# Two-layer masked-attention stack in raw Bass: new PSUM bank assignment for the value products, with the matching PE waits, and an earlier softmax reciprocal on the Vector engine

A Trainium2 kernel in raw Bass, reviewed for correctness before it was run.

## The reference

~~~python
import numpy as np
import jax
import jax.numpy as jnp
def _softmax(x, axis=-1):
    return jax.nn.softmax(x, axis=axis)
def _gelu(x):
    return jax.nn.gelu(x, approximate=True)
def _silu(x):
    return jax.nn.silu(x)
def _sigmoid(x):
    return jax.nn.sigmoid(x)
def _layernorm(x, axis=-1, eps=1e-05):
    m = jnp.mean(x, axis=axis, keepdims=True)
    v = jnp.var(x, axis=axis, keepdims=True)
    return (x - m) / jnp.sqrt(v + eps)
def _scatter_add(tgt, idx, src, axis=0):
    return tgt.at[idx].add(src)
def _segment_sum(src, seg, n):
    return jax.ops.segment_sum(src, seg, n)
kernel_name = 'mk_adj_preln_d2_adj_r2_e9e8a5'
def setup_inputs(seed: int=0):
    np.random.seed(seed)
    _w = jnp.asarray
    def _rec_inputs():
        import jax
        import jax.numpy as jnp
        _gk = jax.random.key(seed)
        x = 7.34e-05 + 1 * jax.random.normal(jax.random.fold_in(_gk, 1), (64, 128, 256), jnp.float32)
        _a = jax.random.bernoulli(jax.random.fold_in(_gk, 2), 0.0625, (128, 128))
        _a = jnp.logical_or(_a, jnp.swapaxes(_a, -1, -2))
        _a = jnp.logical_or(_a, jnp.eye(128, dtype=bool))
        _af = _a.astype(jnp.float32)
        adj = _af
        return (x, adj)
    x, adj = _rec_inputs()
    def _L0_gnn_setup():
        import jax, jax.numpy as jnp
        import numpy as np
        B, N, D, H = (16, 1025, 256, 8)
        LN_EPS = 1e-05
        def _make_mask(key, n):
            n_proto = n - 1
            adj = jax.random.bernoulli(key, 0.03, (n_proto, n_proto)).astype(jnp.float32)
            adj = jnp.clip(adj + adj.T + jnp.eye(n_proto, dtype=jnp.float32), 0.0, 1.0)
            mask = jnp.zeros((n, n), dtype=jnp.float32)
            mask = mask.at[0, :].set(1.0).at[:, 0].set(1.0)
            mask = mask.at[1:, 1:].set(adj)
            return mask
        key = jax.random.key(seed)
        ks = jax.random.split(key, 7)
        s = 1.0 / np.sqrt(D)
        return {'x': jax.random.normal(ks[0], (B, N, D), dtype=jnp.float32), 'w_qkv': jax.random.uniform(ks[1], (D, 3 * D), dtype=jnp.float32, minval=-s, maxval=s), 'w_proj': jax.random.uniform(ks[2], (D, D), dtype=jnp.float32, minval=-s, maxval=s), 'b_proj': jnp.zeros((D,), dtype=jnp.float32), 'ln_gamma': jnp.ones((D,), dtype=jnp.float32), 'ln_beta': jnp.zeros((D,), dtype=jnp.float32), 'attn_mask': _make_mask(ks[3], N)}
    _L0_gnn_all = _L0_gnn_setup()
    _L0_gnn_in = {k: v for k, v in _L0_gnn_all.items() if k in ('w_qkv', 'w_proj', 'b_proj', 'ln_gamma', 'ln_beta')}
    del _L0_gnn_all
    def _L1_gnn_setup():
        import jax, jax.numpy as jnp
        import numpy as np
        B, N, D, H = (4, 1024, 256, 8)
        HD = D // H
        key = jax.random.key(seed)
        ks = jax.random.split(key, 10)
        x = jax.random.normal(ks[0], (B, N, D), dtype=jnp.float32)
        adj = (jax.random.uniform(ks[1], (N, N)) < 0.1).astype(jnp.float32)
        s = 1.0 / np.sqrt(D)
        Wq = jax.random.normal(ks[2], (D, D), dtype=jnp.float32) * s
        Wk = jax.random.normal(ks[3], (D, D), dtype=jnp.float32) * s
        Wv = jax.random.normal(ks[4], (D, D), dtype=jnp.float32) * s
        Wo = jax.random.normal(ks[5], (D, D), dtype=jnp.float32) * s
        bq = jnp.zeros((D,), jnp.float32)
        bk = jnp.zeros((D,), jnp.float32)
        bv = jnp.zeros((D,), jnp.float32)
        bo = jnp.zeros((D,), jnp.float32)
        return {'x': x, 'adj': adj, 'Wq': Wq, 'bq': bq, 'Wk': Wk, 'bk': bk, 'Wv': Wv, 'bv': bv, 'Wo': Wo, 'bo': bo}
    _L1_gnn_all = _L1_gnn_setup()
    _L1_gnn_in = {k: v for k, v in _L1_gnn_all.items() if k in ('Wq', 'bq', 'Wk', 'bk', 'Wv', 'bv', 'Wo', 'bo')}
    del _L1_gnn_all
    return {'x': x, 'adj': adj, 'L0_gnn_w_qkv': _L0_gnn_in['w_qkv'], 'L0_gnn_w_proj': _L0_gnn_in['w_proj'], 'L0_gnn_b_proj': _L0_gnn_in['b_proj'], 'L0_gnn_ln_gamma': _L0_gnn_in['ln_gamma'], 'L0_gnn_ln_beta': _L0_gnn_in['ln_beta'], 'L1_gnn_Wq': _L1_gnn_in['Wq'], 'L1_gnn_bq': _L1_gnn_in['bq'], 'L1_gnn_Wk': _L1_gnn_in['Wk'], 'L1_gnn_bk': _L1_gnn_in['bk'], 'L1_gnn_Wv': _L1_gnn_in['Wv'], 'L1_gnn_bv': _L1_gnn_in['bv'], 'L1_gnn_Wo': _L1_gnn_in['Wo'], 'L1_gnn_bo': _L1_gnn_in['bo']}
def reference(x, adj, L0_gnn_w_qkv, L0_gnn_w_proj, L0_gnn_b_proj, L0_gnn_ln_gamma, L0_gnn_ln_beta, L1_gnn_Wq, L1_gnn_bq, L1_gnn_Wk, L1_gnn_bk, L1_gnn_Wv, L1_gnn_bv, L1_gnn_Wo, L1_gnn_bo):
    import jax
    import jax.numpy as jnp
    def _L0_gnn_ref(x, w_qkv, w_proj, b_proj, ln_gamma, ln_beta, attn_mask):
        import jax, jax.numpy as jnp
        import numpy as np
        B, N, D, H = (16, 1025, 256, 8)
        LN_EPS = 1e-05
        def _make_mask(key, n):
            n_proto = n - 1
            adj = jax.random.bernoulli(key, 0.03, (n_proto, n_proto)).astype(jnp.float32)
            adj = jnp.clip(adj + adj.T + jnp.eye(n_proto, dtype=jnp.float32), 0.0, 1.0)
            mask = jnp.zeros((n, n), dtype=jnp.float32)
            mask = mask.at[0, :].set(1.0).at[:, 0].set(1.0)
            mask = mask.at[1:, 1:].set(adj)
            return mask
        b, n, d = x.shape
        hd = d // H
        scale = hd ** (-0.5)
        qkv = (x @ w_qkv).reshape(b, n, 3, H, hd).transpose(2, 0, 3, 1, 4)
        q, k, v = (qkv[0], qkv[1], qkv[2])
        attn = jnp.einsum('bhnd,bhmd->bhnm', q, k) * scale
        attn = jnp.where(attn_mask[None, None] == 0, -jnp.inf, attn)
        attn = jax.nn.softmax(attn, axis=-1)
        o = jnp.einsum('bhnm,bhmd->bhnd', attn, v).transpose(0, 2, 1, 3).reshape(b, n, d)
        o = o @ w_proj + b_proj
        mu = jnp.mean(o, axis=-1, keepdims=True)
        var = jnp.mean(jnp.square(o - mu), axis=-1, keepdims=True)
        ln = (o - mu) * jax.lax.rsqrt(var + LN_EPS) * ln_gamma + ln_beta
        return o + ln
    def _L1_gnn_ref(x, adj, Wq, bq, Wk, bk, Wv, bv, Wo, bo):
        import jax, jax.numpy as jnp
        import numpy as np
        B, N, D, H = (4, 1024, 256, 8)
        HD = D // H
        b, n, d = x.shape
        q = (x @ Wq + bq).reshape(b, n, H, HD)
        k = (x @ Wk + bk).reshape(b, n, H, HD)
        v = (x @ Wv + bv).reshape(b, n, H, HD)
        scores = jnp.einsum('bqhd,bkhd->bhqk', q, k) / jnp.sqrt(jnp.float32(HD))
        scores = scores + (1.0 - adj)[None, None, :, :] * -1000000000.0
        attn = jax.nn.softmax(scores, axis=-1)
        out = jnp.einsum('bhqk,bkhd->bqhd', attn, v).reshape(b, n, d)
        return out @ Wo + bo
    h = jnp.maximum(_layernorm(x, axis=-1), 0.0)
    x = x + _L0_gnn_ref(h, L0_gnn_w_qkv, L0_gnn_w_proj, L0_gnn_b_proj, L0_gnn_ln_gamma, L0_gnn_ln_beta, adj)
    h = jnp.maximum(_layernorm(x, axis=-1), 0.0)
    x = x + _L1_gnn_ref(h, adj, L1_gnn_Wq, L1_gnn_bq, L1_gnn_Wk, L1_gnn_bk, L1_gnn_Wv, L1_gnn_bv, L1_gnn_Wo, L1_gnn_bo)
    return x
_drawn_inputs = setup_inputs
def setup_inputs(seed=0):
    import zlib
    import numpy as np
    out = dict(_drawn_inputs(seed))
    spreads = {'L0_gnn_b_proj': (0.0, 0.1),
     'L0_gnn_ln_gamma': (1.0, 0.2),
     'L0_gnn_ln_beta': (0.0, 0.1),
     'L1_gnn_bq': (0.0, 0.8),
     'L1_gnn_bk': (0.0, 0.8),
     'L1_gnn_bv': (0.0, 0.1),
     'L1_gnn_bo': (0.0, 0.1)}
    factors = {'L1_gnn_Wq': 3.035, 'L1_gnn_Wk': 2.884}
    for name, (base, spread) in spreads.items():
        noise = np.random.default_rng([zlib.crc32(name.encode()), seed]).standard_normal(out[name].shape)
        drawn = base * np.exp(spread * noise) if base else spread * noise
        out[name] = jnp.asarray(drawn.astype(out[name].dtype))
    for name, factor in factors.items():
        out[name] = (out[name] * factor).astype(out[name].dtype)
    return out
~~~

## The kernel before

This version passed the check below.

~~~python
import concourse.bass as bass
from concourse import mybir
from contextlib import ExitStack
fp32 = mybir.dt.float32
fp32r = mybir.dt.float32r
ALU = mybir.AluOpType
ACT = mybir.ActivationFunctionType
BATCHES, TOK, D, HEADS = 64, 128, 256, 8
HD = D // HEADS
KC = D // 128
QUADS = 128 // HD
G = 4
GROUPS = BATCHES // G
UNITS = 2 * BATCHES
SLOTS = 8
LN_EPS = 1e-5
SCALE = float(HD) ** -0.5
MASKED_FIRST = 1e30
MASKED_SECOND = 1e9
UNIT_OF_SLOT = [("A", 0), ("A", 1), ("A", 2), ("B", 0), ("A", 3), ("B", 1), ("B", 2), ("B", 3)]
PIECES = [
    ([("QK", "B", 0)], [("V", "B", 0)]),
    ([("QK", "B", 1)], [("V", "B", 1)]),
    ([("QK", "B", 2), ("T", "A", 0), ("T", "A", 1)], [("QK", "B", 3)]),
    ([("V", "B", 2), ("T", "A", 2), ("T", "A", 3)], [("V", "B", 3)]),
    ([("QK", "A", 0)], [("V", "A", 0)]),
    ([("QK", "A", 1)], [("V", "A", 1), ("T", "B", 0), ("T", "B", 1)]),
    ([("QK", "A", 2)], [("V", "A", 2), ("T", "B", 2)]),
    ([("QK", "A", 3)], [("V", "A", 3), ("T", "B", 3)]),
]
NORM_ATTN_SLOTS = (2, 3, 4, 6)
X_BETA_SLOTS = (3, 4, 5, 7)
FIRST_PIECES = [("T", "A", b) for b in range(G)] + [(k, "A", i) for i in range(G) for k in ("QK", "V")]
def wait_apart(engine, semaphore, value, passed):
    engine.wait_ge(semaphore, value)
    engine.sem_inc(passed, 1)
class Pass:
    def __init__(self, g, a=True, b=True, ahead=True):
        self.g, self.a, self.b, self.ahead = g, a, b, ahead
        self.first, self.last = not b, not a
    def active(self, slot):
        return self.a if UNIT_OF_SLOT[slot][0] == "A" else self.b
    def unit(self, slot):
        before = sum(self.active(s) for s in range(slot))
        if self.first:
            return before
        if self.last:
            return UNITS - G + before
        return self.g * SLOTS - G + before
    def pieces(self, slot, half):
        out = []
        for kind, stream, i in PIECES[slot][half]:
            if stream == "A" and self.ahead:
                out.append((kind, stream, i, self.g + 1))
            if stream == "B" and kind == "T" and self.a:
                out.append((kind, stream, i, self.g))
            if stream == "B" and kind != "T" and self.b:
                out.append((kind, stream, i, self.g - 1))
        return out
    def finished(self, slot):
        if slot > 0:
            if not self.active(slot - 1):
                return None
            stream, b = UNIT_OF_SLOT[slot - 1]
            return stream, b, (self.g if stream == "A" else self.g - 1), self.unit(slot - 1)
        if isinstance(self.g, int) and self.g < 2:
            return None
        return "B", G - 1, self.g - 2, self.unit(0) - 1
HEAD_ORDER = [q + QUADS * c for q in range(QUADS) for c in range(KC)]
END = ("B", G - 1, GROUPS - 1, UNITS - 1)
def each_slot(engine, slot_of):
    for slot in range(SLOTS):
        slot_of(Pass(0, b=False), slot)
    slot_of(Pass(1), 0)
    with engine.Fori(1, GROUPS - 1) as g:
        for slot in range(1, SLOTS):
            slot_of(Pass(g), slot)
        slot_of(Pass(g + 1), 0)
    for slot in range(1, SLOTS):
        slot_of(Pass(GROUPS - 1, ahead=False), slot)
    for slot in range(SLOTS):
        slot_of(Pass(GROUPS, a=False, ahead=False), slot)
def unit_of_b(b, group):
    return (group + 1) * SLOTS - G + UNIT_OF_SLOT.index(("B", b))
def gnn_stack_kernel(nc, x, adj, w_qkv, w_proj, b_proj, ln_gamma, ln_beta,
                     Wq, bq, Wk, bk, Wv, bv, Wo, bo, out):
    ctx = ExitStack()
    with ctx:
        def sb(name, shape, dt=fp32):
            return ctx.enter_context(nc.sbuf_tensor(name, shape, dt))
        def bank(name):
            return ctx.enter_context(nc.psum_tensor(name, [128, 512], fp32))
        def sem(name):
            return ctx.enter_context(nc.semaphore(name))
        def per_stream(name):
            return {"A": sem(name + "_a"), "B": sem(name + "_b")}
        w_in = {s: sb(f"w_in_{s}", [128, KC, 3 * D]) for s in "AB"}
        w_hi = {s: sb(f"w_hi_{s}", [128, KC, 3 * D], fp32r) for s in "AB"}
        w_lo = {s: sb(f"w_lo_{s}", [128, KC, 3 * D], fp32r) for s in "AB"}
        w_out = {s: sb(f"w_out_{s}", [128, KC, D]) for s in "AB"}
        adjacency = sb("adjacency", [TOK, TOK])
        penalty = {s: sb(f"penalty_{s}", [TOK, TOK]) for s in "AB"}
        ident = sb("ident", [128, 128])
        gamma_row = sb("gamma_row", [128, D])
        beta_row = sb("beta_row", [128, D])
        bproj_row = sb("bproj_row", [128, D])
        bo_row = sb("bo_row", [128, D])
        bqk_col = sb("bqk_col", [128, 2 * KC])
        bv_col = sb("bv_col", [128, KC])
        bv_wide = sb("bv_wide", [128, KC, 128])
        eps_col = sb("eps_col", [128, G])
        power_col = sb("power_col", [128, G])
        x_in = sb("x_in", [TOK, G, D])
        x_beta = sb("x_beta", [TOK, G, D])
        normed = {s: sb(f"normed_{s}", [TOK, G, D]) for s in "AB"}
        hT_hi = {s: sb(f"hT_hi_{s}", [128, KC, G * TOK], fp32r) for s in "AB"}
        hT_lo = {s: sb(f"hT_lo_{s}", [128, KC, G * TOK], fp32r) for s in "AB"}
        qkT = {s: sb(f"qkT_{s}", [128, 2 * KC, G * TOK]) for s in "AB"}
        v = {s: sb(f"v_{s}", [TOK, G, D]) for s in "AB"}
        attn_out = sb("attn_out", [TOK, G, D])
        attn_ln = sb("attn_ln", [TOK, G, D])
        x_mid = sb("x_mid", [TOK, G, D])
        x_mid_bias = sb("x_mid_bias", [TOK, G, D])
        y = sb("y", [TOK, G, D])
        moments = {s: sb(f"moments_{s}", [TOK, G, 6]) for s in "ABO"}
        mean_var = {s: sb(f"mean_var_{s}", [TOK, G, 2]) for s in "ABO"}
        var_eps = {s: sb(f"var_eps_{s}", [TOK, G]) for s in "ABO"}
        rstd = {s: sb(f"rstd_{s}", [TOK, G]) for s in "ABO"}
        neg_scores = sb("neg_scores", [TOK, HEADS, TOK])
        neg_max = sb("neg_max", [TOK, HEADS])
        probs = sb("probs", [TOK, HEADS, TOK])
        row_sum = sb("row_sum", [TOK, HEADS])
        recip = sb("recip", [TOK, HEADS])
        recip_wide = sb("recip_wide", [TOK, HEADS, HD])
        probsT = sb("probsT", [TOK, HEADS, TOK])
        recipT = sb("recipT", [128, KC, TOK])
        oT = sb("oT", [128, KC, TOK])
        head_bank = [bank(f"head_bank{j}") for j in range(QUADS)]
        half_bank = [bank(f"half_bank{j}") for j in range(2)]
        recip_out_bank = bank("recip_out_bank")
        oT_bank = bank("oT_bank")
        scores_ps = [head_bank[h % QUADS][:, (h // QUADS) * TOK:(h // QUADS + 1) * TOK] for h in range(HEADS)]
        rT_ps, out_ps, oT_ps = recip_out_bank[:, 0:256], recip_out_bank[:, 256:512], oT_bank[:, 0:256]
        s_weights, s_rows, s_adj = sem("weights_loaded"), sem("rows_loaded"), sem("adj_loaded")
        s_load = [sem(f"x_loaded{b}") for b in range(G)]
        s_store = [sem(f"y_stored{b}") for b in range(G)]
        s_pool_const, s_dve_const, s_bias_mm = sem("pool_consts"), sem("dve_consts"), sem("bias_product")
        s_scores, s_pT, s_rT = sem("scores_done"), sem("probsT_halves_done"), sem("recipT_done")
        s_pv, s_out = sem("pv_done"), sem("out_done")
        s_T, s_V, s_QK = per_stream("hT_done"), per_stream("v_done"), per_stream("qk_done")
        s_T_hi, s_T_sb = per_stream("hT_hi_copied"), per_stream("hT_lo_copied")
        s_V_sb, s_QK_sb = per_stream("v_copied"), per_stream("qk_copied")
        s_pT_sb = [sem("probsT_low_copied"), sem("probsT_high_copied")]
        s_rT_sb, s_oT_sb, s_out_read = sem("recipT_copied"), sem("oT_scaled"), sem("out_read")
        s_passed_dve, s_passed_sp = sem("dve_waits_passed"), sem("sp_waits_passed")
        s_negmax, s_exp, s_recip = sem("masked_with_max"), sem("exp_done"), sem("recip_done")
        s_recip_wide = sem("recip_widened")
        s_moments = {s: sem(f"moments_done_{s}") for s in "ABO"}
        s_stats = {s: sem(f"stats_done_{s}") for s in "ABO"}
        s_vareps = {s: sem(f"vareps_done_{s}") for s in "ABO"}
        s_rstd = {s: sem(f"rstd_done_{s}") for s in "ABO"}
        s_norm = {s: sem(f"normed_{s}") for s in "ABO"}
        s_mid_part = sem("x_mid_parts")
        s_mid, s_mid_bias = sem("x_mid_done"), sem("x_mid_bias_done")
        s_xbeta = sem("x_beta_done")
        block = ctx.enter_context(nc.Block())
        DVE_CONSTS = 14
        @block.sync
        def _(sp):
            def load_x(b, group):
                sp.dma_start(x_in[:, b, :], x[group * G + b, :, :]).then_inc(s_load[b], 16)
            for b in range(G):
                load_x(b, 0)
            for b in range(G):
                sp.sem_inc(s_store[b], 16)
            sp.dma_start(w_in["A"][:], w_qkv.rearrange("(c p) n -> p c n", p=128)).then_inc(s_weights, 16)
            sp.dma_start(w_out["A"][:], w_proj.rearrange("(c p) n -> p c n", p=128)).then_inc(s_weights, 16)
            sp.dma_start(adjacency[:], adj).then_inc(s_adj, 16)
            for i, w in enumerate((Wq, Wk, Wv)):
                sp.dma_start(w_in["B"][:, :, i * D:(i + 1) * D],
                             w.rearrange("(c p) n -> p c n", p=128)).then_inc(s_weights, 16)
            sp.dma_start(w_out["B"][:], Wo.rearrange("(c p) n -> p c n", p=128)).then_inc(s_weights, 16)
            for t, row in ((gamma_row, ln_gamma), (beta_row, ln_beta), (bproj_row, b_proj), (bo_row, bo)):
                sp.dma_start(t[:], row.rearrange("(a n) -> a n", a=1).broadcast_to([128, D])).then_inc(s_rows, 16)
            with nc.allow_non_contiguous_dma(reason="bias columns, 256 floats each"):
                for t, col in ((bqk_col[:, 0:KC], bq), (bqk_col[:, KC:2 * KC], bk), (bv_col[:], bv)):
                    sp.dma_start(t, col.rearrange("(c p) -> p c", p=128)).then_inc(s_rows, 16)
            def store(unit):
                if unit is not None and unit[0] == "B":
                    _, b, group, n = unit
                    wait_apart(sp, s_out_read, n + 1, s_passed_sp)
                    sp.dma_start(out[group * G + b, :, :], y[:, b, :]).then_inc(s_store[b], 16)
            def slot_of(p, slot):
                if p.ahead and slot == 1:
                    for b in range(G):
                        wait_apart(sp, s_norm["A"], (p.g + 1) * G, s_passed_sp)
                        wait_apart(sp, s_xbeta, p.g * G + b + 1, s_passed_sp)
                        load_x(b, p.g + 1)
                store(p.finished(slot))
            each_slot(sp, slot_of)
            store(END)
            for b in range(G):
                sp.wait_ge(s_store[b], 16 * (GROUPS + 1))
        @block.gpsimd
        def _(pool):
            nc.gpsimd.memset(ident[:], 0.0).then_inc(s_pool_const, 1)
            nc.gpsimd.memset(eps_col[:], LN_EPS).then_inc(s_pool_const, 1)
            nc.gpsimd.memset(power_col[:], -0.5).then_inc(s_pool_const, 1)
            pool.wait_ge(s_pool_const, 3)
            nc.gpsimd.affine_select(out=ident[:], in_=ident[:], compare_op=ALU.not_equal, fill=1.0, base=0,
                                    pattern=[[-1, 128]], channel_multiplier=1).then_inc(s_pool_const, 1)
            def rstd_of(kind, b0, n, group):
                count = group * (G // n) + b0 // n + 1
                pool.wait_ge(s_stats[kind], group * G + b0 + n)
                nc.gpsimd.tensor_tensor(var_eps[kind][:, b0:b0 + n], mean_var[kind][:, b0:b0 + n, 1],
                                        eps_col[:, 0:n], ALU.add).then_inc(s_vareps[kind], 1)
                pool.wait_ge(s_vareps[kind], count)
                nc.gpsimd.tensor_tensor(rstd[kind][:, b0:b0 + n], var_eps[kind][:, b0:b0 + n],
                                        power_col[:, 0:n], ALU.pow).then_inc(s_rstd[kind], 1)
            def x_beta_of(b, group):
                pool.wait_ge(s_load[b], (group + 1) * 16)
                if not (isinstance(group, int) and group == 0):
                    pool.wait_ge(s_mid, (group - 1) * G + b + 1)
                nc.gpsimd.tensor_tensor(x_beta[:, b, :], x_in[:, b, :], beta_row[:], ALU.add).then_inc(s_xbeta, 1)
            def x_mid_of(b, group):
                done = (group * G + b) * 2
                pool.wait_ge(s_norm["O"], group * G + b + 1)
                nc.gpsimd.tensor_tensor(attn_ln[:, b, :], attn_ln[:, b, :], gamma_row[:],
                                        ALU.mult).then_inc(s_mid_part, 1)
                pool.wait_ge(s_mid_part, done + 1)
                nc.gpsimd.tensor_tensor(attn_out[:, b, :], attn_out[:, b, :], attn_ln[:, b, :],
                                        ALU.add).then_inc(s_mid_part, 1)
                pool.wait_ge(s_mid_part, done + 2)
                pool.wait_ge(s_xbeta, group * G + b + 1)
                nc.gpsimd.tensor_tensor(x_mid[:, b, :], attn_out[:, b, :], x_beta[:, b, :],
                                        ALU.add).then_inc(s_mid, 1)
            def x_mid_bias_of(b, group):
                pool.wait_ge(s_mid, group * G + b + 1)
                if not (isinstance(group, int) and group == 0):
                    pool.wait_ge(s_out_read, unit_of_b(b, group - 1) + 1)
                nc.gpsimd.tensor_tensor(x_mid_bias[:, b, :], x_mid[:, b, :], bo_row[:],
                                        ALU.add).then_inc(s_mid_bias, 1)
            pool.wait_ge(s_rows, 16 * 7)
            for b in range(0, G, 2):
                rstd_of("A", b, 2, 0)
            for b in range(G):
                x_beta_of(b, 0)
            pool.wait_ge(s_dve_const, DVE_CONSTS)
            def slot_of(p, slot):
                if p.a and 4 <= slot:
                    rstd_of("B", slot - 4, 1, p.g)
                if p.ahead and slot in (2, 3):
                    rstd_of("A", 2 * (slot - 2), 2, p.g + 1)
                if p.a and slot in NORM_ATTN_SLOTS:
                    b = NORM_ATTN_SLOTS.index(slot)
                    rstd_of("O", b, 1, p.g)
                    x_mid_of(b, p.g)
                if p.ahead and slot in X_BETA_SLOTS:
                    x_beta_of(X_BETA_SLOTS.index(slot), p.g + 1)
                if slot == 0 and p.b:
                    x_mid_bias_of(2, p.g - 1)
                if slot == 1 and p.b:
                    x_mid_bias_of(3, p.g - 1)
                if slot == 5 and p.a:
                    x_mid_bias_of(0, p.g)
                if slot == 7 and p.a:
                    x_mid_bias_of(1, p.g)
            each_slot(pool, slot_of)
        @block.tensor
        def _(pe):
            copied = {"T": s_T_sb, "V": s_V_sb, "QK": s_QK_sb}
            def transposed_h(stream, b, group, units):
                pe.wait_ge(s_norm[stream], group * G + b + 1)
                if units is not None:
                    pe.wait_ge(s_negmax, units * HEADS)
                for c in range(KC):
                    mm = nc.tensor.transpose(head_bank[b][:, c * 128:(c + 1) * 128],
                                             normed[stream][:, b, c * 128:(c + 1) * 128], ident[:])
                mm.then_inc(s_T[stream], 1)
            def parts(a_hi, a_lo, b_hi, b_lo):
                return (a_hi, b_hi), (a_hi, b_lo), (a_lo, b_hi)
            def values(stream, b, group, bank):
                pe.wait_ge(s_T_sb[stream], group * G + b + 1)
                for t, (h, w) in enumerate(parts(hT_hi[stream], hT_lo[stream], w_hi[stream], w_lo[stream])):
                    for c in range(KC):
                        mm = nc.tensor.matmul(bank[:, 0:D], h[:, c, b * TOK:(b + 1) * TOK], w[:, c, 2 * D:3 * D],
                                              start=(t == 0 and c == 0), stop=(t == 2 and c == KC - 1))
                mm.then_inc(s_V[stream], 1)
            def queries_keys(stream, m, group, bank):
                pe.wait_ge(s_T_sb[stream], (group + 1) * G)
                for t, (h, w) in enumerate(parts(hT_hi[stream], hT_lo[stream], w_hi[stream], w_lo[stream])):
                    for c in range(KC):
                        mm = nc.tensor.matmul(bank[:], w[:, c, m * 128:(m + 1) * 128], h[:, c, :],
                                              start=(t == 0 and c == 0), stop=(t == 2 and c == KC - 1))
                mm.then_inc(s_QK[stream], 1)
            def piece_copied(p, slot, half):
                for kind, stream, i, group in p.pieces(slot, half):
                    if kind != "T":
                        pe.wait_ge(copied[kind][stream], group * G + i + 1)
            def piece_before_copied(p, slot, half):
                if slot > 0:
                    piece_copied(p, slot - 1, half)
                elif p.first or p.last:
                    piece_copied_at_ends(p, half)
                else:
                    pe.wait_ge((s_QK_sb, s_V_sb)[half]["A"], (p.g + 1) * G)
            def piece_copied_at_ends(p, half):
                if p.first:
                    pe.wait_ge((s_QK_sb, s_V_sb)[half]["A"], G)
            def pieces(p, slot, half, done):
                for kind, stream, i, group in p.pieces(slot, half):
                    if kind == "T":
                        transposed_h(stream, i, group, p.unit(slot) + p.active(slot))
                        continue
                    if done is not None:
                        pe.wait_ge(s_pT_sb[half], done[3] + 1)
                    piece_before_copied(p, slot, half)
                    (values if kind == "V" else queries_keys)(stream, i, group, half_bank[half])
            def scores(stream, b, group, n, p, slot):
                if b == 0:
                    pe.wait_ge(s_QK_sb[stream], (group + 1) * G)
                if not (p.first and slot == 0):
                    pe.wait_ge(s_negmax, n * HEADS)
                if slot > 0:
                    transposes = [q for half in range(2) for q in p.pieces(slot - 1, half) if q[0] == "T"]
                    for _, last_stream, last, its_group in transposes[-1:]:
                        pe.wait_ge(s_T_sb[last_stream], its_group * G + last + 1)
                elif not p.first:
                    pe.wait_ge(s_T_sb["B"], p.g * G)
                tokens = slice(b * TOK, (b + 1) * TOK)
                for h in range(HEADS):
                    c, lanes = h // QUADS, slice(HD * (h % QUADS), HD * (h % QUADS + 1))
                    nc.tensor.matmul(scores_ps[h], qkT[stream][lanes, c, tokens],
                                     qkT[stream][lanes, KC + c, tokens],
                                     start=True, stop=True).then_inc(s_scores, 1)
            def transposed_probs(n, p, slot):
                first = p is not None and p.first and slot == 1
                for half in range(2):
                    pe.wait_ge(s_exp, n * HEADS + 4 * (half + 1))
                    if not first:
                        pe.wait_ge(s_pT_sb[half], n)
                    if p is not None:
                        piece_before_copied(p, slot, half)
                    for i in range(4):
                        mm = nc.tensor.transpose(half_bank[half][:, i * TOK:(i + 1) * TOK],
                                                 probs[:, 4 * half + i, :], ident[:])
                    mm.then_inc(s_pT, 1)
                pe.wait_ge(s_recip_wide, n + 1)
                if not first:
                    pe.wait_ge(s_out_read, n)
                for c in range(KC):
                    mm = nc.tensor.transpose(rT_ps[:, c * TOK:(c + 1) * TOK],
                                             recip_wide[:, c * QUADS:(c + 1) * QUADS, :].rearrange("p h d -> p (h d)"),
                                             ident[:])
                mm.then_inc(s_rT, 1)
            def probs_values(stream, b, group, n):
                pe.wait_ge(s_V_sb[stream], group * G + b + 1)
                for half in range(2):
                    pe.wait_ge(s_pT_sb[half], n + 1)
                    if half == 0 and not (isinstance(n, int) and n == 0):
                        pe.wait_ge(s_oT_sb, n)
                    for i in range(4 * half, 4 * half + 4):
                        h = HEAD_ORDER[i]
                        c, lanes = h // QUADS, slice(HD * (h % QUADS), HD * (h % QUADS + 1))
                        mm = nc.tensor.matmul(oT_ps[lanes, c * TOK:(c + 1) * TOK],
                                              v[stream][:, b, h * HD:(h + 1) * HD],
                                              probsT[:, i, :], start=True, stop=True, skip_group_check=True)
                mm.then_inc(s_pv, 1)
            def output(stream, n):
                pe.wait_ge(s_oT_sb, n + 1)
                pe.wait_ge(s_rT_sb, n + 1)
                for c in range(KC):
                    mm = nc.tensor.matmul(out_ps, oT[:, c, :], w_out[stream][:, c, :],
                                          start=(c == 0), stop=(c == KC - 1))
                mm.then_inc(s_out, 1)
            def slot_of(p, slot):
                done = p.finished(slot)
                if done is not None:
                    transposed_probs(done[3], p, slot)
                if p.active(slot):
                    stream, b = UNIT_OF_SLOT[slot]
                    scores(stream, b, p.g if stream == "A" else p.g - 1, p.unit(slot), p, slot)
                if done is not None:
                    probs_values(*done)
                pieces(p, slot, 0, done)
                if done is not None:
                    output(done[0], done[3])
                pieces(p, slot, 1, done)
            pe.wait_ge(s_pool_const, 4)
            pe.wait_ge(s_dve_const, DVE_CONSTS - 1)
            for c in range(KC):
                mm = nc.tensor.matmul(out_ps, bv_wide[:, c, :], w_out["B"][:, c, :], start=(c == 0), stop=(c == KC - 1))
            mm.then_inc(s_bias_mm, 1)
            pe.wait_ge(s_dve_const, DVE_CONSTS)
            for kind, stream, i in FIRST_PIECES:
                if kind == "T":
                    transposed_h(stream, i, 0, None)
                    continue
                if i > 0:
                    pe.wait_ge(copied[kind][stream], i)
                if kind == "QK":
                    queries_keys(stream, i, 0, half_bank[0])
                else:
                    values(stream, i, 0, half_bank[1])
            each_slot(pe, slot_of)
            transposed_probs(END[3], None, None)
            probs_values(*END)
            output(END[0], END[3])
        @block.scalar
        def _(act):
            def copy_piece(kind, stream, i, group, half):
                if kind == "T":
                    act.wait_ge(s_T[stream], group * G + i + 1)
                    nc.scalar.activation(hT_hi[stream][:, :, i * TOK:(i + 1) * TOK],
                                         head_bank[i][:, 0:256].rearrange("p (c t) -> p c t", c=KC),
                                         ACT.Relu).then_inc(s_T_hi[stream], 1)
                if kind == "V":
                    act.wait_ge(s_V[stream], group * G + i + 1)
                    nc.scalar.copy(v[stream][:, i, :], half_bank[half][:, 0:D]).then_inc(s_V_sb[stream], 1)
            def tail(done):
                n = done[3]
                act.wait_ge(s_pT, 2 * n + 1)
                nc.scalar.copy(probsT[:, 0:4, :].rearrange("p h t -> p (h t)"), half_bank[0][:]).then_inc(s_pT_sb[0], 1)
                act.wait_ge(s_rT, n + 1)
                nc.scalar.copy(recipT[:].rearrange("p c t -> p (c t)"), rT_ps).then_inc(s_rT_sb, 1)
            def exps(n):
                for i, h in enumerate(HEAD_ORDER):
                    act.wait_ge(s_negmax, n * HEADS + i + 1)
                    nc.scalar.activation(probs[:, i, :], neg_scores[:, i, :], ACT.Exp, scale=-1.0,
                                         bias=neg_max[:, h:h + 1], accum_out=row_sum[:, h:h + 1]).then_inc(s_exp, 1)
            def slot_of(p, slot):
                done = p.finished(slot)
                if done is not None:
                    tail(done)
                if p.active(slot):
                    exps(p.unit(slot))
                for half in range(2):
                    for q in p.pieces(slot, half):
                        copy_piece(*q, half)
            for q in FIRST_PIECES:
                copy_piece(*q, 0, 1)
            each_slot(act, slot_of)
            tail(END)
        @block.vector
        def _(dve):
            count = [0]
            def const(ins):
                count[0] += 1
                ins.then_inc(s_dve_const, 1)
                dve.wait_ge(s_dve_const, count[0])
            def stats(kind, source, b, group):
                nc.vector.bn_stats(moments[kind][:, b, :], source).then_inc(s_moments[kind], 1)
                wait_apart(dve, s_moments[kind], group * G + b + 1, s_passed_dve)
                nc.vector.bn_aggr(mean_var[kind][:, b, :], moments[kind][:, b, :]).then_inc(s_stats[kind], 1)
            def stats_in(b, group):
                dve.wait_ge(s_load[b], (group + 1) * 16)
                stats("A", x_in[:, b, :], b, group)
            def stats_mid(b, group):
                dve.wait_ge(s_mid, group * G + b + 1)
                stats("B", x_mid[:, b, :], b, group)
            def norm(kind, target, source, b, group):
                nc.vector.tensor_scalar(target[:, b, :], source[:, b, :], mean_var[kind][:, b, 0:1],
                                        rstd[kind][:, b:b + 1], ALU.subtract, ALU.mult).then_inc(s_norm[kind], 1)
            def norm_in(pair, group):
                dve.wait_ge(s_rstd["A"], group * 2 + pair + 1)
                for b in (2 * pair, 2 * pair + 1):
                    norm("A", normed["A"], x_in, b, group)
            def norm_mid(b, group):
                dve.wait_ge(s_rstd["B"], group * G + b + 1)
                norm("B", normed["B"], x_mid, b, group)
            def norm_attn(b, group):
                dve.wait_ge(s_rstd["O"], group * G + b + 1)
                norm("O", attn_ln, attn_out, b, group)
            def recip_of(n):
                dve.wait_ge(s_exp, (n + 1) * HEADS)
                nc.vector.reciprocal(recip[:], row_sum[:]).then_inc(s_recip, 1)
                dve.wait_ge(s_recip, n + 1)
                nc.vector.tensor_copy(recip_wide[:],
                                      recip[:].unsqueeze(2).to_broadcast([TOK, HEADS, HD])).then_inc(s_recip_wide, 1)
            def probsT_high(n):
                dve.wait_ge(s_pT, 2 * n + 2)
                nc.vector.tensor_copy(probsT[:, 4:8, :].rearrange("p h t -> p (h t)"),
                                      half_bank[1][:]).then_inc(s_pT_sb[1], 1)
            def mask_max(stream, n):
                for i, h in enumerate(HEAD_ORDER):
                    if h < QUADS:
                        wait_apart(dve, s_scores, n * HEADS + QUADS + h + 1, s_passed_dve)
                    nc.vector.tensor_tensor_reduce(out=neg_scores[:, i, :], in0=scores_ps[h], in1=penalty[stream][:],
                                                   scale=1.0, scalar=3e38, op0=ALU.add, op1=ALU.min,
                                                   accum_out=neg_max[:, h:h + 1]).then_inc(s_negmax, 1)
            def scale_oT(n):
                dve.wait_ge(s_pv, n + 1)
                dve.wait_ge(s_rT_sb, n + 1)
                nc.vector.tensor_tensor(oT[:].rearrange("p c t -> p (c t)"), oT_ps,
                                        recipT[:].rearrange("p c t -> p (c t)"), ALU.mult).then_inc(s_oT_sb, 1)
            def copy_qk(stream, m, group, half):
                dve.wait_ge(s_QK[stream], group * G + m + 1)
                if stream == "A":
                    nc.vector.tensor_copy(qkT[stream][:, m, :], half_bank[half][:]).then_inc(s_QK_sb[stream], 1)
                else:
                    nc.vector.tensor_scalar(qkT[stream][:, m, :], half_bank[half][:], bqk_col[:, m:m + 1], None,
                                            ALU.add).then_inc(s_QK_sb[stream], 1)
            def hT_rest(stream, b, group):
                dve.wait_ge(s_T_hi[stream], group * G + b + 1)
                tokens = slice(b * TOK, (b + 1) * TOK)
                nc.vector.scalar_tensor_tensor(
                    out=hT_lo[stream][:, :, tokens], in0=head_bank[b][:, 0:256].rearrange("p (c t) -> p c t", c=KC),
                    scalar=0.0, in1=hT_hi[stream][:, :, tokens].bitcast(fp32),
                    op0=ALU.max, op1=ALU.subtract).then_inc(s_T_sb[stream], 1)
            def read_output(done):
                stream, b, group, n = done
                dve.wait_ge(s_out, n + 1)
                if stream == "A":
                    nc.vector.tensor_tensor(attn_out[:, b, :], out_ps, bproj_row[:], ALU.add).then_inc(s_out_read, 1)
                    dve.wait_ge(s_out_read, n + 1)
                    stats("O", attn_out[:, b, :], b, group)
                else:
                    dve.wait_ge(s_mid_bias, group * G + b + 1)
                    dve.wait_ge(s_store[b], 16 * (group + 1))
                    nc.vector.tensor_tensor(y[:, b, :], out_ps, x_mid_bias[:, b, :], ALU.add).then_inc(s_out_read, 1)
            def slot_of(p, slot):
                done = p.finished(slot)
                if done is not None:
                    recip_of(done[3])
                    probsT_high(done[3])
                if p.active(slot):
                    mask_max(UNIT_OF_SLOT[slot][0], p.unit(slot))
                if done is not None:
                    scale_oT(done[3])
                if p.ahead and slot in (2, 3):
                    norm_in(slot - 2, p.g + 1)
                if p.a and slot in NORM_ATTN_SLOTS:
                    norm_attn(NORM_ATTN_SLOTS.index(slot), p.g)
                if p.a and slot >= 4:
                    norm_mid(slot - 4, p.g)
                for q in p.pieces(slot, 0):
                    if q[0] == "QK":
                        copy_qk(*q[1:], 0)
                if done is not None:
                    read_output(done)
                for q in p.pieces(slot, 1):
                    if q[0] == "QK":
                        copy_qk(*q[1:], 1)
                for half in range(2):
                    for q in p.pieces(slot, half):
                        if q[0] == "T":
                            hT_rest(*q[1:])
                if p.ahead and slot in (1, 2):
                    for b in (2 * slot - 2, 2 * slot - 1):
                        stats_in(b, p.g + 1)
                if p.a and slot in (3, 4, 5, 6):
                    stats_mid(slot - 3, p.g)
            for b in range(G):
                stats_in(b, 0)
            dve.wait_ge(s_weights, 16 * 6)
            dve.wait_ge(s_rows, 16 * 7)
            dve.wait_ge(s_adj, 16)
            for s in "AB":
                for c in range(KC):
                    const(nc.vector.tensor_scalar(w_in[s][:, c, 0:D], w_in[s][:, c, 0:D], -SCALE, None, ALU.mult))
            for s in "AB":
                const(nc.vector.tensor_copy(w_hi[s][:], w_in[s][:]))
                const(nc.vector.tensor_tensor(w_lo[s][:], w_in[s][:], w_hi[s][:].bitcast(fp32), ALU.subtract))
            const(nc.vector.tensor_scalar(bqk_col[:, 0:KC], bqk_col[:, 0:KC], -SCALE, None, ALU.mult))
            const(nc.vector.tensor_scalar(penalty["A"][:], adjacency[:], 0.0, MASKED_FIRST, ALU.is_equal, ALU.mult))
            const(nc.vector.tensor_scalar(penalty["B"][:], adjacency[:], -1.0, 1.0, ALU.mult, ALU.add))
            const(nc.vector.tensor_scalar(penalty["B"][:], penalty["B"][:], MASKED_SECOND, None, ALU.mult))
            const(nc.vector.tensor_copy(bv_wide[:], bv_col[:].unsqueeze(2).to_broadcast([128, KC, 128])))
            dve.wait_ge(s_bias_mm, 1)
            const(nc.vector.tensor_tensor(bo_row[:], out_ps, bo_row[:], ALU.add))
            assert count[0] == DVE_CONSTS
            for pair in range(2):
                norm_in(pair, 0)
            for kind, stream, i in FIRST_PIECES:
                if kind == "T":
                    hT_rest(stream, i, 0)
                if kind == "QK":
                    copy_qk(stream, i, 0, 0)
            each_slot(dve, slot_of)
            recip_of(END[3])
            probsT_high(END[3])
            scale_oT(END[3])
            read_output(END)
_INS = ["x", "adj", "L0_gnn_w_qkv", "L0_gnn_w_proj", "L0_gnn_b_proj", "L0_gnn_ln_gamma", "L0_gnn_ln_beta",
        "L1_gnn_Wq", "L1_gnn_bq", "L1_gnn_Wk", "L1_gnn_bk", "L1_gnn_Wv", "L1_gnn_bv", "L1_gnn_Wo", "L1_gnn_bo"]
def kernel(**inputs):
    import numpy as np
    import concourse.bacc as bacc
    from concourse.bass_utils import run_bass_kernel_spmd
    nc = bacc.Bacc("TRN2", target_bir_lowering=False, num_devices=1)
    arrays, args = {}, []
    for name in _INS:
        a = np.ascontiguousarray(inputs[name])
        arrays[f"in_{name}"] = a
        args.append(nc.dram_tensor(f"in_{name}", a.shape, mybir.dt.from_np(a.dtype), kind="ExternalInput").ap())
    args.append(nc.dram_tensor("out_x", (BATCHES, TOK, D), fp32, kind="ExternalOutput").ap())
    gnn_stack_kernel(nc, *args)
    return run_bass_kernel_spmd(nc, [arrays], core_ids=[0]).results[0]["out_x"]
~~~

## The change

The second-half value products move out of `half_bank[1]` into `oT_bank`, which is idle between `scale_oT` of one unit and `probs_values` of the next. The probability transposes of the upper half then no longer wait for ScalarE to copy a value product. The PE waits are rewritten per bank through `piece_bank`, and waits already made by `transposed_probs` or `probs_values` are dropped from `pieces`. The reciprocal of the row sums moves to the end of the unit's own slot, so that `recip_wide` is ready when the next slot starts.

~~~diff
--- before.py
+++ after.py
@@ -140,8 +140,10 @@
         recip_out_bank = bank("recip_out_bank")
         oT_bank = bank("oT_bank")
         scores_ps = [head_bank[h % QUADS][:, (h // QUADS) * TOK:(h // QUADS + 1) * TOK] for h in range(HEADS)]
         rT_ps, out_ps, oT_ps = recip_out_bank[:, 0:256], recip_out_bank[:, 256:512], oT_bank[:, 0:256]
+        def piece_bank(kind, half):
+            return oT_bank if (kind, half) == ("V", 1) else half_bank[half]
         s_weights, s_rows, s_adj = sem("weights_loaded"), sem("rows_loaded"), sem("adj_loaded")
         s_load = [sem(f"x_loaded{b}") for b in range(G)]
         s_store = [sem(f"y_stored{b}") for b in range(G)]
         s_pool_const, s_dve_const, s_bias_mm = sem("pool_consts"), sem("dve_consts"), sem("bias_product")
@@ -292,31 +294,30 @@
                     for c in range(KC):
                         mm = nc.tensor.matmul(bank[:], w[:, c, m * 128:(m + 1) * 128], h[:, c, :],
                                               start=(t == 0 and c == 0), stop=(t == 2 and c == KC - 1))
                 mm.then_inc(s_QK[stream], 1)
-            def piece_copied(p, slot, half):
-                for kind, stream, i, group in p.pieces(slot, half):
-                    if kind != "T":
-                        pe.wait_ge(copied[kind][stream], group * G + i + 1)
-            def piece_before_copied(p, slot, half):
+            def piece_before_copied(p, slot, bank):
                 if slot > 0:
-                    piece_copied(p, slot - 1, half)
-                elif p.first or p.last:
-                    piece_copied_at_ends(p, half)
-                else:
-                    pe.wait_ge((s_QK_sb, s_V_sb)[half]["A"], (p.g + 1) * G)
-            def piece_copied_at_ends(p, half):
-                if p.first:
-                    pe.wait_ge((s_QK_sb, s_V_sb)[half]["A"], G)
+                    for half in range(2):
+                        for kind, stream, i, group in p.pieces(slot - 1, half):
+                            if kind != "T" and piece_bank(kind, half) is bank:
+                                pe.wait_ge(copied[kind][stream], group * G + i + 1)
+                elif not p.last:
+                    if bank is half_bank[0]:
+                        pe.wait_ge(s_QK_sb["A"], (p.g + 1) * G)
+                    if bank is oT_bank:
+                        pe.wait_ge(s_V_sb["A"], (p.g + 1) * G)
             def pieces(p, slot, half, done):
                 for kind, stream, i, group in p.pieces(slot, half):
                     if kind == "T":
                         transposed_h(stream, i, group, p.unit(slot) + p.active(slot))
                         continue
-                    if done is not None:
+                    bank = piece_bank(kind, half)
+                    if done is not None and bank is not oT_bank:
                         pe.wait_ge(s_pT_sb[half], done[3] + 1)
-                    piece_before_copied(p, slot, half)
-                    (values if kind == "V" else queries_keys)(stream, i, group, half_bank[half])
+                    if done is None:
+                        piece_before_copied(p, slot, bank)
+                    (values if kind == "V" else queries_keys)(stream, i, group, bank)
             def scores(stream, b, group, n, p, slot):
                 if b == 0:
                     pe.wait_ge(s_QK_sb[stream], (group + 1) * G)
                 if not (p.first and slot == 0):
@@ -339,9 +340,9 @@
                     pe.wait_ge(s_exp, n * HEADS + 4 * (half + 1))
                     if not first:
                         pe.wait_ge(s_pT_sb[half], n)
                     if p is not None:
-                        piece_before_copied(p, slot, half)
+                        piece_before_copied(p, slot, half_bank[half])
                     for i in range(4):
                         mm = nc.tensor.transpose(half_bank[half][:, i * TOK:(i + 1) * TOK],
                                                  probs[:, 4 * half + i, :], ident[:])
                     mm.then_inc(s_pT, 1)
@@ -352,10 +353,12 @@
                     mm = nc.tensor.transpose(rT_ps[:, c * TOK:(c + 1) * TOK],
                                              recip_wide[:, c * QUADS:(c + 1) * QUADS, :].rearrange("p h d -> p (h d)"),
                                              ident[:])
                 mm.then_inc(s_rT, 1)
-            def probs_values(stream, b, group, n):
+            def probs_values(stream, b, group, n, p, slot):
                 pe.wait_ge(s_V_sb[stream], group * G + b + 1)
+                if p is not None:
+                    piece_before_copied(p, slot, oT_bank)
                 for half in range(2):
                     pe.wait_ge(s_pT_sb[half], n + 1)
                     if half == 0 and not (isinstance(n, int) and n == 0):
                         pe.wait_ge(s_oT_sb, n)
@@ -380,9 +383,9 @@
                 if p.active(slot):
                     stream, b = UNIT_OF_SLOT[slot]
                     scores(stream, b, p.g if stream == "A" else p.g - 1, p.unit(slot), p, slot)
                 if done is not None:
-                    probs_values(*done)
+                    probs_values(*done, p, slot)
                 pieces(p, slot, 0, done)
                 if done is not None:
                     output(done[0], done[3])
                 pieces(p, slot, 1, done)
@@ -400,12 +403,12 @@
                     pe.wait_ge(copied[kind][stream], i)
                 if kind == "QK":
                     queries_keys(stream, i, 0, half_bank[0])
                 else:
-                    values(stream, i, 0, half_bank[1])
+                    values(stream, i, 0, piece_bank("V", 1))
             each_slot(pe, slot_of)
             transposed_probs(END[3], None, None)
-            probs_values(*END)
+            probs_values(*END, None, None)
             output(END[0], END[3])
         @block.scalar
         def _(act):
             def copy_piece(kind, stream, i, group, half):
@@ -415,9 +418,9 @@
                                          head_bank[i][:, 0:256].rearrange("p (c t) -> p c t", c=KC),
                                          ACT.Relu).then_inc(s_T_hi[stream], 1)
                 if kind == "V":
                     act.wait_ge(s_V[stream], group * G + i + 1)
-                    nc.scalar.copy(v[stream][:, i, :], half_bank[half][:, 0:D]).then_inc(s_V_sb[stream], 1)
+                    nc.scalar.copy(v[stream][:, i, :], piece_bank("V", half)[:, 0:D]).then_inc(s_V_sb[stream], 1)
             def tail(done):
                 n = done[3]
                 act.wait_ge(s_pT, 2 * n + 1)
                 nc.scalar.copy(probsT[:, 0:4, :].rearrange("p h t -> p (h t)"), half_bank[0][:]).then_inc(s_pT_sb[0], 1)
@@ -520,9 +523,8 @@
                     nc.vector.tensor_tensor(y[:, b, :], out_ps, x_mid_bias[:, b, :], ALU.add).then_inc(s_out_read, 1)
             def slot_of(p, slot):
                 done = p.finished(slot)
                 if done is not None:
-                    recip_of(done[3])
                     probsT_high(done[3])
                 if p.active(slot):
                     mask_max(UNIT_OF_SLOT[slot][0], p.unit(slot))
                 if done is not None:
@@ -537,8 +539,10 @@
                     if q[0] == "QK":
                         copy_qk(*q[1:], 0)
                 if done is not None:
                     read_output(done)
+                if p.active(slot):
+                    recip_of(p.unit(slot))
                 for q in p.pieces(slot, 1):
                     if q[0] == "QK":
                         copy_qk(*q[1:], 1)
                 for half in range(2):
@@ -576,9 +580,8 @@
                     hT_rest(stream, i, 0)
                 if kind == "QK":
                     copy_qk(stream, i, 0, 0)
             each_slot(dve, slot_of)
-            recip_of(END[3])
             probsT_high(END[3])
             scale_oT(END[3])
             read_output(END)
 _INS = ["x", "adj", "L0_gnn_w_qkv", "L0_gnn_w_proj", "L0_gnn_b_proj", "L0_gnn_ln_gamma", "L0_gnn_ln_beta",
~~~

## The check

The check is the build for the chip, then a run in the instruction-level simulator with its race detector on. The run must end, and the outputs must be finite and agree with the reference within bounds. The ways it can end:

A. it passes
B. a data race: two accesses to the same memory (SBUF, PSUM or DRAM) that nothing orders, a PSUM bank conflict among them
C. a semaphore race: a wait that different increments can meet, or an increment or clear that is not ordered with a wait and can change what the wait sees
D. deadlock or hang: instructions wait on each other for ever, whether the build finds the cycle, the simulator stops, or the run times out
E. NaN or inf turns up in an output or on the way
F. wrong values: finite, but they differ from the reference by more than the check allows
G. a read of memory that was never written or still holds another tile's data, or an access out of bounds
H. the build refuses the kernel: no space, an operand or instruction that the hardware rules do not allow, or a check of the builder such as low-precision accumulation
I. the chip stops the program with an error

## The review, before the run

**Reciprocal move.** `recip_of(p.unit(slot))` runs once per active slot, 128 times in all. Unit 127 is covered by slot 7 of the last pass, so dropping `recip_of(END[3])` is right.
- `recip_wide` is overwritten for n only after `scale_oT(n-1)`, whose `s_rT_sb` wait follows PE's read.
- `row_sum` is rewritten by exps(n+1) only after `tail(n)`. That waits `s_rT`, which follows `s_recip_wide`.
- `neg_scores` stays protected: the `s_exp` wait still precedes the next `mask_max`.
- No cycle appears. The `s_exp` wait needs only this slot's `mask_max` and the earlier `tail`.

**`oT_bank`, steady passes.** In each slot PE writes oT, DVE reads it, PE writes V and ACT copies V.
- oT read before V write: `output` waits `s_oT_sb` n+1 before `pieces(p, slot, 1, done)`.
- V copy before the next oT: `probs_values` calls `piece_before_copied(p, slot, oT_bank)`. At slot 0 this becomes `s_V_sb["A"] >= (p.g + 1) * G`, which matches V A3 of slot 7.
- Both regions are columns 0:256, so the reuse is total and ordering is essential.

**`half_bank`.**
- Bank 0 keeps its waits, including V B2 at slot 3, which stays in `half_bank[0]` for both PE and ACT.
- Bank 1 holds only transposes and QK B3. Slot 3 waits for QK B3's copy.

**First pass.**
- `FIRST_PIECES` waits for each preceding V copy.
- The copy of V A3 precedes exps(0) on ACT, and PE waits on `s_exp` before the first oT.
- Slots 4, 6 and 7 have `done` None. Slot 4 follows the `output` of slot 3. Slots 6 and 7 each see a V in the preceding slot and wait for it.

**Last pass, `Pass(GROUPS, a=False, ahead=False)`.** This deserves the least trust. Active slots are 3, 5, 6 and 7, so `finished` is None at slots 1, 2 and 3, and no `probs_values` runs there. The group is 15.
- Slot 0: V B0 goes into `oT_bank`.
- Slot 1: V B1 goes into `oT_bank` after `s_V_sb["B"] >= 61`.
- Slot 2: QK B2 goes into bank 0 and QK B3 into bank 1. No V piece, and no access to `oT_bank`.
- Slot 3: V B2 goes into bank 0, then V B3 into `oT_bank`.

For V B3, `piece_before_copied(p, 3, oT_bank)` looks only at `p.pieces(slot - 1, half)`, the pieces of slot 2. Both are QK, so no wait is emitted. The last reader of `oT_bank` is ACT's copy of V B1, which raises `s_V_sb["B"]` to 62, and PE does not wait for 62 before this write.

Other paths do not close it:
- Between the two V products PE waits on `s_QK_sb["B"]` 62 to 64, `s_negmax` 992 and `s_T_sb["B"]` up to 64.
- The QK copies are on DVE. In slots 1 and 2 DVE waits only on `s_QK`.
- `s_negmax` 992 and the `s_T_sb` counts were reached in pass 15.
- ACT's next event after the V B1 copy is exps(124), which PE first waits for in slot 4.

Before the change, V B1, QK B3 and V B3 shared `half_bank[1]`. QK B3 waited for V B1's copy and V B3 for QK B3's copy. Moving V to `oT_bank` broke that chain, and the one-slot lookback does not replace it.

PE's write of V B3 is therefore unordered against ACT's read of V B1. By timing the read finishes long before, behind two QK groups and their DVE copies, so values would probably be right. A detector that asks for ordering will report it. The Trainium skill's page "PSUM — Partial Sum Buffer" says two engines in one bank and quadrant must be kept apart by semaphores.

**Others.** Shapes, dtypes and group flags are unchanged: the V group opens with start and closes with stop, and each oT product is its own group. Numerics are untouched. Semaphores keep one incrementing engine each.

Chances: A 11%, B 81%, C 3%, D 2%, E 0.5%, F 1%, G 0.5%, H 0.5%, I 0.5%.

Forecast: B

## The result

The version failed with a data race.

~~~text
PsumBankConflict: PSUM bank conflict (core 0): PE WRITE(oT_bank) and the earlier Activation READ(oT_bank) both use PSUM bank 7, partitions 0-31, and nothing orders them: the earlier instruction is Activation instruction #1494 and engine PE is only synchronized with Activation instructions through #1493. Two engines may not access one 2048-byte PSUM bank within the same 32-partition quadrant at the same time, reads included and whether or not their bytes overlap (here partitions 0-127 on Activation and 0-127 on PE): the bank is one single-ported RAM per partition and the hardware does not arbitrate. On trn2 the NEFF runs to completion and NRT reports TRAINIUM_NC_ERROR_TYPE_PSUM_COLLISION (NRT_EXEC_COMPLETED_WITH_ERR, code 1004), a colliding read can return corrupted data and a colliding Activation or DVE write is mostly dropped; measured for every pairing of a PE write, an Activation read or write and a DVE read or write in one block, clean across quadrants and across banks. Order the two with a semaphore wait, or put them on different banks. (neuron-cc's scheduler fences such pairs, in a pass concourse does not run; Tile serializes the accesses to each PSUM bank.)
Prior Instruction I-2929 : ACT TensorCopy wait:S[v_done_b]>=62 out=[dt.float32@v_B_set+256:[[1024, 128], [1, 256]]] in=[dt.float32@oT_bank_set:[[512, 128], [1, 256]]]  update:S[v_copied_b]++1
Current Instruction I-2036 :  PE Matmult wait:S[hT_lo_copied_b]>=64 out=[dt.float32@oT_bank_set:[[512, 128], [1, 256]]] in=[dt.float32r@w_hi_B_set+512:[[1536, 128], [1, 256]], dt.float32r@hT_hi_B_set+384:[[1024, 128], [1, 128]]] start_tensor_calc=True stop_tensor_calc=False tile_size=(128, 128) tile_position=(0, 0) 
~~~

## The repair

A later version passed the same check. Against the failing version:

~~~diff
--- before.py
+++ after.py
@@ -316,6 +316,8 @@
                         pe.wait_ge(s_pT_sb[half], done[3] + 1)
                     if done is None:
                         piece_before_copied(p, slot, bank)
+                        if kind == "V" and slot == 3:
+                            pe.wait_ge(s_V_sb[stream], group * G + 2)
                     (values if kind == "V" else queries_keys)(stream, i, group, bank)
             def scores(stream, b, group, n, p, slot):
                 if b == 0:
~~~

## Why

The fault is the one-slot lookback of the new `piece_before_copied`, which `pieces` calls only `if done is None:`, together with `piece_bank` putting second-half V products in `oT_bank`. For `slot > 0` it looks at `p.pieces(slot - 1, half)` alone. If the previous slot put nothing into the bank, no wait is emitted.

Between two second-half V products that is normally harmless. In every slot of the `Fori` loop `done` exists, so `probs_values` runs and itself calls `piece_before_copied(p, slot, oT_bank)`. In a steady pass, slot 2 therefore waits for the copy of V B1 before slot 3 writes V B3.

The last pass, `Pass(GROUPS, a=False, ahead=False)`, breaks this. Its active slots are 3, 5, 6 and 7, so `finished` returns None at slots 1, 2 and 3. PE's `oT_bank` traffic in those three slots is then:

- slot 1: V B1 written, after `s_V_sb["B"]` reaches 61;
- slot 2: nothing, since its pieces are QK B2 and QK B3;
- slot 3: V B3 written, with a lookback that finds only QK pieces, so no wait on `s_V_sb["B"]` 62.

ACT reads V B1 out of `oT_bank` in between. Nothing PE passes on the way implies that read: the `s_QK_sb` waits come from DVE, which in slots 1 and 2 waits only on `s_QK`.

The message matches piece by piece. The ACT copy waits `S[v_done_b]>=62`, which is 15·4+1+1, and writes `v_B_set+256`, column block b = 1. The PE matmul waits `S[hT_lo_copied_b]>=64`, which is 15·4+3+1, and reads `hT_hi_B_set+384`, the tokens of b = 3.

The ACT numbers also count out from 1. Up to and including the copy of V B1 there are 124·8 = 992 exponentials, 124·2 = 248 tail copies, 128 T copies, 64 A value copies and 62 B value copies. The sum is 1494. So #1494 is the copy of V B1 and #1493 the copy of V B0, the one PE waited for with 61.

Before the change V B1, QK B3 and V B3 shared `half_bank[1]`. QK B3 waited for V B1's copy, and V B3 waited for QK B3's copy. Moving V alone removed the middle link.

The repair adds `if kind == "V" and slot == 3:` with `pe.wait_ge(s_V_sb[stream], group * G + 2)`. At group 15 the value is 62, exactly the increment of the conflicting copy. It sits under `if done is None:`. Slot 3 of the first pass has `done`, and its `b=False` removes V B pieces anyway; steady slots 3 have `done`. So it fires only in the last pass.

This is a real ordering of write after read, not a silenced check. ACT's copy depends on nothing PE issues after V B1, so no cycle arises. The wait also fires before V B2, which goes to `half_bank[0]` and does not need it; either wait alone would order V B3, and the first leaves the second already satisfied.

The move of `recip_of` and the dropped `if done is not None` waits play no part. The later version differs by these two lines alone and passed, so the check finds nothing else wrong with them.

The evidence does not settle whether the values would have come out wrong: the run stopped at the conflict, and only ordering was judged.

## On a chip

It can do harm: the Trainium skill's page "PSUM — Partial Sum Buffer" says that a TensorE write and a ScalarE access to one bank and quadrant at the same time raise a collision error, and that colliding reads mostly return wrong data. Whether the two would overlap in time is not shown; PE reaches V B3 only after two QK groups and their DVE copies, so the code suggests the read is usually over, but nothing guarantees it.

## The review in hindsight

The review was right, down to the two accesses and the missing value 62. What decided it was listing the `oT_bank` traffic of the last pass slot by slot, instead of checking only the steady pass. It had noted that `finished` is None at slots 1 to 3, so the wait inside `probs_values` disappears there. It then saw that for V B3 the lookback "looks only at `p.pieces(slot - 1, half)`, the pieces of slot 2", and those pieces leave the bank untouched.

It then tested every other wait PE makes in between (`s_QK_sb`, `s_negmax`, `s_T_sb`) for a hidden path through ACT and found none. That is what turned a suspicion into a forecast. Comparing with the old chain through `half_bank[1]` explained why the earlier version had been safe.

Its remark that values would probably be right rests on a timing guess that no run tests. Its sentence on the steady passes, "In each slot PE writes oT, DVE reads it, PE writes V and ACT copies V", is loose, since slot 2 has no value product; the forecast did not rest on it.

## What to carry to other kernels

When buffers are reassigned to other banks, list for each bank, before every access, the last access by each other engine, and check that a wait reaches it, in the prologue and the final drain pass as well as the steady loop. A wait that looks back a fixed one slot does not cover an access from before a slot that skipped the bank; find the other wait that does. If a step that carries a wait is optional, check what orders the accesses when that step is absent. Moving one user out of a shared bank can also remove ordering that the others had supplied by passing through it.
